# Self-attention loop: retimed K/V group splits on ScalarE and VectorE, and the last PV product moved inside the query projection

A Trainium2 kernel in raw Bass, reviewed for correctness before it was run.

## The reference

~~~python
import numpy as np
import jax
import jax.numpy as jnp
def _softmax(x, axis=-1):
    return jax.nn.softmax(x, axis=axis)
def _gelu(x):
    return jax.nn.gelu(x, approximate=True)
def _silu(x):
    return jax.nn.silu(x)
def _sigmoid(x):
    return jax.nn.sigmoid(x)
def _layernorm(x, axis=-1, eps=1e-05):
    m = jnp.mean(x, axis=axis, keepdims=True)
    v = jnp.var(x, axis=axis, keepdims=True)
    return (x - m) / jnp.sqrt(v + eps)
def _scatter_add(tgt, idx, src, axis=0):
    return tgt.at[idx].add(src)
def _segment_sum(src, seg, n):
    return jax.ops.segment_sum(src, seg, n)
kernel_name = 'mk_decoder_preln_d1_seqx_r8_1fa57f'
def setup_inputs(seed: int=0):
    np.random.seed(seed)
    _w = jnp.asarray
    def _rec_inputs():
        import jax
        import jax.numpy as jnp
        _rk = jax.random.key(seed)
        x = 7.22e-05 + 1 * jax.random.normal(jax.random.fold_in(_rk, 1), (8, 128, 512), jnp.float32)
        _lenS = 128 - jax.random.randint(jax.random.fold_in(_rk, 7), (8,), 0, max(1, 128 // 4) + 1, jnp.int32)
        _lenS2 = 128 - jax.random.randint(jax.random.fold_in(_rk, 8), (8,), 0, max(1, 128 // 4) + 1, jnp.int32)
        _ctx_4096P = jax.random.normal(jax.random.fold_in(_rk, 11), (8, 16, 512), jnp.float32)
        _ctx_4096c = jax.random.dirichlet(jax.random.fold_in(_rk, 511), 0.3 * jnp.ones((16,), jnp.float32), (8, 128))
        _ctx_4096t = jnp.einsum('bsk,bkd->bsd', _ctx_4096c, _ctx_4096P)
        _ctx_4096t = _ctx_4096t * jax.lax.rsqrt(jnp.mean(jnp.square(_ctx_4096t)) + 1e-12) * 0.953939
        ctx_4096 = 4.13588e-05 + 0.999923 * (_ctx_4096t + 0.3 * jax.random.normal(jax.random.fold_in(_rk, 611), (8, 128, 512), jnp.float32))
        _validS = jnp.arange(128)[None, :] < _lenS[:, None]
        _validS2 = jnp.arange(128)[None, :] < _lenS2[:, None]
        _causal = jnp.tril(jnp.ones((128, 128), dtype=bool))
        mask_BxSxS2_bk0 = jnp.logical_not(jnp.broadcast_to(_validS2[:, None, :], (8, 128, 128)))
        return (x, ctx_4096, mask_BxSxS2_bk0)
    x, ctx_4096, mask_BxSxS2_bk0 = _rec_inputs()
    def _L0_attn_setup():
        import jax, jax.numpy as jnp
        import numpy as np
        import math
        DIM, NH, NKV, HD = (512, 32, 8, 128)
        BLOCK, NBLK, TOPK = (32, 128, 16)
        def apply_rope(x, cos, sin):
            b, l, h, d = x.shape
            xr = x.reshape(b, l, h, d // 2, 2)
            xe, xo = (xr[..., 0], xr[..., 1])
            c = cos[None, :, None, :]
            s = sin[None, :, None, :]
            oe = xe * c - xo * s
            oo = xe * s + xo * c
            return jnp.stack([oe, oo], axis=-1).reshape(b, l, h, d)
        key = jax.random.key(seed)
        ks = jax.random.split(key, 8)
        x = jax.random.normal(ks[0], (1, 1, DIM), dtype=jnp.float32)
        start_pos = 512
        inv_freq = 1.0 / 500000.0 ** (np.arange(0, HD, 2, dtype=np.float32) / HD)
        ang = np.float32(start_pos) * inv_freq
        freqs_cos = jnp.asarray(np.cos(ang))[None, :]
        freqs_sin = jnp.asarray(np.sin(ang))[None, :]
        sc = 0.02
        wq = jax.random.normal(ks[1], (NH * HD, DIM), dtype=jnp.float32) * sc
        wk = jax.random.normal(ks[2], (NKV * HD, DIM), dtype=jnp.float32) * sc
        wv = jax.random.normal(ks[3], (NKV * HD, DIM), dtype=jnp.float32) * sc
        wo = jax.random.normal(ks[4], (DIM, NH * HD), dtype=jnp.float32) * sc
        k_cache = jax.random.normal(ks[5], (NBLK, BLOCK, NKV, HD), dtype=jnp.float32)
        v_cache = jax.random.normal(ks[6], (NBLK, BLOCK, NKV, HD), dtype=jnp.float32)
        block_idx = jnp.sort(jax.random.randint(ks[7], (TOPK,), 0, NBLK, dtype=jnp.int32))
        return {'x': x, 'freqs_cos': freqs_cos, 'freqs_sin': freqs_sin, 'wq': wq, 'wk': wk, 'wv': wv, 'wo': wo, 'k_cache': k_cache, 'v_cache': v_cache, 'block_idx': block_idx}
    _L0_attn_all = _L0_attn_setup()
    _L0_attn_in = {k: v for k, v in _L0_attn_all.items() if k in ('freqs_cos', 'freqs_sin', 'wq', 'wk', 'wv', 'wo', 'k_cache', 'v_cache', 'block_idx')}
    del _L0_attn_all
    def _L0_xattn_setup():
        import jax, jax.numpy as jnp
        import numpy as np
        B, LQ, LK, D, H, DH = (2, 128, 128, 512, 32, 128)
        EPS = 1e-05
        def _rmsnorm(x, weight):
            var = jnp.mean(jnp.square(x), axis=-1, keepdims=True)
            return x * jax.lax.rsqrt(var + EPS) * weight
        key = jax.random.key(seed)
        ks = jax.random.split(key, 8)
        scale = 0.02
        return {'hidden_states': jax.random.normal(ks[0], (B, LQ, D), jnp.float32), 'key_value_states': jax.random.normal(ks[1], (B, LK, D), jnp.float32), 'attention_mask': jax.random.randint(ks[2], (B, LQ, LK), 0, 2) > 0, 'position_bias': jax.random.normal(ks[3], (H, LQ, LK), jnp.float32), 'ln_weight': jnp.ones((D,), jnp.float32), 'w_q': jax.random.normal(ks[4], (H * DH, D), jnp.float32) * scale, 'w_k': jax.random.normal(ks[5], (H * DH, D), jnp.float32) * scale, 'w_v': jax.random.normal(ks[6], (H * DH, D), jnp.float32) * scale, 'w_out': jax.random.normal(ks[7], (D, H * DH), jnp.float32) * scale}
    _L0_xattn_all = _L0_xattn_setup()
    _L0_xattn_in = {k: v for k, v in _L0_xattn_all.items() if k in ('position_bias', 'ln_weight', 'w_q', 'w_k', 'w_v', 'w_out')}
    del _L0_xattn_all
    def _L0_ffn_setup():
        import jax, jax.numpy as jnp
        import numpy as np
        D_MODEL = 512
        D_FF = 4 * D_MODEL
        B, S = (2, 256)
        key = jax.random.key(seed)
        kx, k1, kb1, k2, kb2 = jax.random.split(key, 5)
        s1 = 1.0 / np.sqrt(D_MODEL)
        s2 = 1.0 / np.sqrt(D_FF)
        return {'x': jax.random.normal(kx, (B, S, D_MODEL), dtype=jnp.float32), 'W1': jax.random.normal(k1, (D_MODEL, D_FF), dtype=jnp.float32) * s1, 'b1': jax.random.normal(kb1, (D_FF,), dtype=jnp.float32) * 0.01, 'W2': jax.random.normal(k2, (D_FF, D_MODEL), dtype=jnp.float32) * s2, 'b2': jax.random.normal(kb2, (D_MODEL,), dtype=jnp.float32) * 0.01}
    _L0_ffn_all = _L0_ffn_setup()
    _L0_ffn_in = {k: v for k, v in _L0_ffn_all.items() if k in ('W1', 'b1', 'W2', 'b2')}
    del _L0_ffn_all
    return {'x': x, 'ctx_4096': ctx_4096, 'mask_BxSxS2_bk0': mask_BxSxS2_bk0, 'L0_attn_freqs_cos': _L0_attn_in['freqs_cos'], 'L0_attn_freqs_sin': _L0_attn_in['freqs_sin'], 'L0_attn_wq': _L0_attn_in['wq'], 'L0_attn_wk': _L0_attn_in['wk'], 'L0_attn_wv': _L0_attn_in['wv'], 'L0_attn_wo': _L0_attn_in['wo'], 'L0_attn_k_cache': _L0_attn_in['k_cache'], 'L0_attn_v_cache': _L0_attn_in['v_cache'], 'L0_attn_block_idx': _L0_attn_in['block_idx'], 'L0_xattn_position_bias': _L0_xattn_in['position_bias'], 'L0_xattn_ln_weight': _L0_xattn_in['ln_weight'], 'L0_xattn_w_q': _L0_xattn_in['w_q'], 'L0_xattn_w_k': _L0_xattn_in['w_k'], 'L0_xattn_w_v': _L0_xattn_in['w_v'], 'L0_xattn_w_out': _L0_xattn_in['w_out'], 'L0_ffn_W1': _L0_ffn_in['W1'], 'L0_ffn_b1': _L0_ffn_in['b1'], 'L0_ffn_W2': _L0_ffn_in['W2'], 'L0_ffn_b2': _L0_ffn_in['b2']}
def reference(x, ctx_4096, mask_BxSxS2_bk0, L0_attn_freqs_cos, L0_attn_freqs_sin, L0_attn_wq, L0_attn_wk, L0_attn_wv, L0_attn_wo, L0_attn_k_cache, L0_attn_v_cache, L0_attn_block_idx, L0_xattn_position_bias, L0_xattn_ln_weight, L0_xattn_w_q, L0_xattn_w_k, L0_xattn_w_v, L0_xattn_w_out, L0_ffn_W1, L0_ffn_b1, L0_ffn_W2, L0_ffn_b2):
    import jax
    import jax.numpy as jnp
    def _L0_attn_ref(x, freqs_cos, freqs_sin, wq, wk, wv, wo, k_cache, v_cache, block_idx):
        import jax, jax.numpy as jnp
        import numpy as np
        import math
        DIM, NH, NKV, HD = (512, 32, 8, 128)
        BLOCK, NBLK, TOPK = (32, 128, 16)
        def apply_rope(x, cos, sin):
            b, l, h, d = x.shape
            xr = x.reshape(b, l, h, d // 2, 2)
            xe, xo = (xr[..., 0], xr[..., 1])
            c = cos[None, :, None, :]
            s = sin[None, :, None, :]
            oe = xe * c - xo * s
            oo = xe * s + xo * c
            return jnp.stack([oe, oo], axis=-1).reshape(b, l, h, d)
        b, l, _ = x.shape
        n_rep = NH // NKV
        q = (x @ wq.T).reshape(b, l, NH, HD)
        k = (x @ wk.T).reshape(b, l, NKV, HD)
        v = (x @ wv.T).reshape(b, l, NKV, HD)
        q = apply_rope(q, freqs_cos, freqs_sin)
        k = apply_rope(k, freqs_cos, freqs_sin)
        k_sel = k_cache[block_idx].reshape(-1, NKV, HD)
        v_sel = v_cache[block_idx].reshape(-1, NKV, HD)
        k_full = jnp.concatenate([k_sel, k[0]], axis=0)
        v_full = jnp.concatenate([v_sel, v[0]], axis=0)
        k_full = jnp.repeat(k_full.transpose(1, 0, 2)[None], n_rep, axis=1)
        v_full = jnp.repeat(v_full.transpose(1, 0, 2)[None], n_rep, axis=1)
        qh = q.transpose(0, 2, 1, 3)
        scores = jnp.einsum('bhld,bhtd->bhlt', qh, k_full) / math.sqrt(HD)
        attn = jax.nn.softmax(scores, axis=-1)
        out = jnp.einsum('bhlt,bhtd->bhld', attn, v_full)
        out = out.transpose(0, 2, 1, 3).reshape(b, l, NH * HD)
        return out @ wo.T
    def _L0_xattn_ref(hidden_states, key_value_states, attention_mask, position_bias, ln_weight, w_q, w_k, w_v, w_out):
        import jax, jax.numpy as jnp
        import numpy as np
        B, LQ, LK, D, H, DH = (2, 128, 128, 512, 32, 128)
        EPS = 1e-05
        def _rmsnorm(x, weight):
            var = jnp.mean(jnp.square(x), axis=-1, keepdims=True)
            return x * jax.lax.rsqrt(var + EPS) * weight
        x = _rmsnorm(hidden_states, ln_weight)
        b, lq, _ = x.shape
        lk = key_value_states.shape[1]
        h_q = (x @ w_q.T).reshape(b, lq, H, DH)
        h_k = (key_value_states @ w_k.T).reshape(b, lk, H, DH)
        h_v = (key_value_states @ w_v.T).reshape(b, lk, H, DH)
        score = jnp.einsum('bqhd,bkhd->bhqk', h_q, h_k)
        score = score + position_bias[None]
        m = attention_mask[:, None]
        score = jnp.where(m, score, -jnp.inf)
        score = jax.nn.softmax(score, axis=-1)
        score = jnp.where(m, score, 0.0)
        attn = jnp.einsum('bhqk,bkhd->bqhd', score, h_v).reshape(b, lq, H * DH)
        out = attn @ w_out.T
        return hidden_states + out
    def _L0_ffn_ref(x, W1, b1, W2, b2):
        import jax, jax.numpy as jnp
        import numpy as np
        D_MODEL = 512
        D_FF = 4 * D_MODEL
        B, S = (2, 256)
        orig_shape = x.shape
        flat_x = x.reshape(-1, D_MODEL)
        h = jax.nn.gelu(flat_x @ W1 + b1)
        y = h @ W2
        y = jnp.nan_to_num(y, nan=0.0, posinf=0.0, neginf=0.0)
        return y.reshape(orig_shape) + b2
    x = x + _L0_attn_ref(_layernorm(x, axis=-1), L0_attn_freqs_cos, L0_attn_freqs_sin, L0_attn_wq, L0_attn_wk, L0_attn_wv, L0_attn_wo, L0_attn_k_cache, L0_attn_v_cache, L0_attn_block_idx)
    x = x + _L0_xattn_ref(_layernorm(x, axis=-1), ctx_4096, mask_BxSxS2_bk0, L0_xattn_position_bias, L0_xattn_ln_weight, L0_xattn_w_q, L0_xattn_w_k, L0_xattn_w_v, L0_xattn_w_out)
    x = x + _L0_ffn_ref(_layernorm(x, axis=-1), L0_ffn_W1, L0_ffn_b1, L0_ffn_W2, L0_ffn_b2)
    return x
_drawn_inputs = setup_inputs
def setup_inputs(seed=0):
    import zlib
    import numpy as np
    out = dict(_drawn_inputs(seed))
    spreads = {'L0_xattn_ln_weight': (1.0, 0.6)}
    factors = {'L0_attn_freqs_cos': 2.672,
     'L0_attn_freqs_sin': 3.798,
     'L0_attn_wk': 8.0,
     'L0_attn_wv': 5.979,
     'L0_ffn_b1': 36.181,
     'L0_ffn_b2': 25.298,
     'L0_attn_k_cache': 8.0,
     'L0_attn_v_cache': 8.0}
    for name, (base, spread) in spreads.items():
        noise = np.random.default_rng([zlib.crc32(name.encode()), seed]).standard_normal(out[name].shape)
        drawn = base * np.exp(spread * noise) if base else spread * noise
        out[name] = jnp.asarray(drawn.astype(out[name].dtype))
    for name, factor in factors.items():
        out[name] = (out[name] * factor).astype(out[name].dtype)
    return out
~~~

## The kernel before

This version passed the check below.

Parts that the change does not touch are left out, as marked.

~~~python
from contextlib import ExitStack
import concourse.bass as bass
from concourse import mybir
F32 = mybir.dt.float32
F32R = mybir.dt.float32r
U8 = mybir.dt.uint8
I32 = mybir.dt.int32
ALU = mybir.AluOpType
ACT = mybir.ActivationFunctionType
AX_X = mybir.AxisListType.X
P = 128
B, D = 8, 512
C = D // P
TOK = B * P
HALF = TOK // 2
NH, NKV = 32, 8
REP = NH // NKV
TOPK, BLOCK, NBLK = 16, 32, 128
T = TOPK * BLOCK + P
KT = T // P
KB = T // BLOCK
TH = T // 2
FF = 4 * D
NF = FF // P
UNITS = 2 * NH
FUNITS = 2 * NF
SCALE = float(P) ** -0.5
EPS = 1e-5
NEG = -1e30
def decoder_layer(nc, x, ctxT, mask, fcos, fsin, wq, wk, wv, wo, kc, vc, bidx,
                  xbias, lnw, xwq, xwk, xwv, xwo, w1, b1, w2, b2, out):
    with ExitStack() as ctx:
        def sb(stack, name, shape, dt=F32):
            return stack.enter_context(nc.sbuf_tensor(name, shape, dt))
        def pair(stack, name, shape):
            return sb(stack, name + "_hi", shape, F32R), sb(stack, name + "_lo", shape, F32R)
        def sem(name):
            return ctx.enter_context(nc.semaphore(name))
# ... lines 39 to 119 left out
        bank = ctx.enter_context(nc.psum_tensor("bank", [P, 8, 512], F32))
# ... lines 121 to 126 left out
        L = {}
# ... lines 128 to 171 left out
        def _(sp):
# ... lines 173 to 215 left out
            for ch in range(C):
# ... lines 217 to 219 left out
                elif ch >= 2:
                    sp.wait_ge(s_clo, ch - 1)
                sp.dma_start(c_raw[:, ch % 2, :], ctxT[:, ch, :]).then_inc(s_ctx[ch % 2], 16)
            sp.wait_ge(a["S"], LAST1)
            sp.dma_start(xwk_raw[:, 0], xwk[0]).then_inc(s_xraw["k"][0], 16)
# ... lines 225 to 297 left out
        def _(pool):
# ... lines 299 to 307 left out
            def rotate(h, hp, loads):
# ... lines 309 to 320 left out
                return last
            def split_wq(h, hp, loads, first=False):
                rotate(None if first else h, hp, loads).then_inc(a_rot1, 1)
                pool.wait_ge(a_rot1, h + 1)
                g.tensor_tensor(wq_rot[:, :, :], wq_cos[:, :, :], wq_sin[:, :, :], ALU.add).then_inc(a["rot"], 1)
                pool.wait_ge(a["wqhi"], h + 1)
                pool.wait_ge(a["rot"], h + 1)
                g.tensor_tensor(wq_lo[:, hp], wq_rot[:, :, :], wq_hi[:, hp], ALU.subtract).then_inc(a["wqlo"], 1)
            def split_lo(dst, raw, hi, hi_sem, h, lo_sem):
                pool.wait_ge(hi_sem, h + 1)
# ... lines 331 to 407 left out
            for b in range(B):
                pool.wait_ge(f["acc"], 4 * FUNITS - (4 if b < 4 else 0) - 3 + b % 4)
                if b == 0:
                    pool.wait_ge(s_xb, B)
                g.tensor_tensor(ysum[:, b, :], yacc[:, b, :], xacc[:, b, :], ALU.add).then_inc(f["sum"], 1)
        @block.scalar
        def _(act):
# ... lines 415 to 417 left out
            def ln_sqrt(p, cnt):
                tiles = slice(4 * ((cnt - 1) // (2 if p == 2 else 1)), 4 * ((cnt - 1) // (2 if p == 2 else 1)) + 4)
                act.wait_ge(L[p, "stat"], cnt)
                s.activation(nrm[:, 1, tiles], nrm[:, 0, tiles], ACT.Sqrt).then_inc(L[p, "sqrt"], 1)
# ... lines 422 to 437 left out
            def kv_evac(m):
                if m < 2:
                    act.wait_ge(s_ktr, m + 1)
                    for g_ in range(4):
                        last = copy(K_all[:, TOPK:KB, 4 * m + g_, :],
                                    bank[:, 6, g_ * P:(g_ + 1) * P].rearrange("p (b t) -> p b t", t=BLOCK))
                else:
                    act.wait_ge(s_kvmm, m + 1)
                    last = copy(V_all[:, KT - 1, (m - 2) * D:(m - 1) * D], bank[:, 4 + m % 2, :])
                last.then_inc(s_kvev, 1)
            def wq_split(h, hp):
                act.wait_ge(a["rot"], h + 1)
                copy(wq_hi[:, hp], wq_rot[:, :, :]).then_inc(a["wqhi"], 1)
            def raw_split(hi, raw, in_sem, loads, out_sem):
                act.wait_ge(in_sem, loads)
                copy(hi, raw).then_inc(out_sem, 1)
            def kv_group(grp, slot):
                act.wait_ge(s_kcache, 16 * TOPK)
                act.wait_ge(s_vcache, 16 * TOPK)
                copy(K_hi[:, slot].rearrange("p (b t) -> p b t", t=BLOCK), K_all[:, :, grp, :]).then_inc(a["Khi"], 1)
                copy(V_hi[:, slot], V_all[:, :, bass.ds(grp * P, P)] if not isinstance(grp, int)
                     else V_all[:, :, grp * P:(grp + 1) * P]).then_inc(a["Vhi"], 1)
            def exps(n, slot, i):
                act.wait_ge(a["max"], 4 * n + i + 1)
                s.activation(prob[:, slot, i, :].rearrange("p (a t) -> p a t", a=2), S_bank[i % 2], ACT.Exp,
                             bias=negmax[:, slot, i:i + 1], scale=1.0,
                             accum_out=rowsum[:, slot, i:i + 1]).then_inc(a["exp"], 1)
            def q_evac(n, k, cnt):
                act.wait_ge(a["q"], cnt)
                copy(q_hi[:, k], M_bank).then_inc(a["qhi"], 1)
            ln_sqrt(1, 1)
            wq_split(0, 0)
# ... lines 470 to 489 left out
            act.wait_ge(s_kvev, 4)
            kv_group(0, 0)
            for i in range(4):
                exps(0, 0, i)
            def a_step(it, u):
                n, k = it * 8 + u, u % 2
                h, hp = it * 4 + u // 2, (u // 2) % 2
                static = isinstance(n, int)
                more1, more2 = (not static or n + 1 < UNITS), (not static or n + 2 < UNITS)
                if not (static and n == 0):
                    act.wait_ge(a["pv"], n)
                    copy(oT_hi[:, :], O_bank).then_inc(a["oThi"], 1)
                for j in range(KT):
                    if j == 0:
                        if more1:
                            exps(n + 1, 1 - k, 0)
                        if more2:
                            act.wait_ge(a["q"], n + 3)
                            copy(q_hi[:, k], M_bank).then_inc(a["qhi"], 1)
                    if static and n == UNITS - 1 and j == 3:
                        raw_split(xwv_hi[:, :, :], xwv_raw[:, :, :], s_xvraw, 16, c["vwhi"])
                        for h_ in range(2):
                            raw_split(xwk_hi[:, h_], xwk_raw[:, h_], s_xraw["k"][h_], 16, c["kwhi"])
                            raw_split(xwq_hi[:, h_], xwq_raw[:, h_], s_xraw["q"][h_], 16, c["qwhi"])
                    act.wait_ge(a["tr"], KT * n + j + 1)
                    copy(pT_hi[:, j, :], T_bank[j % 2 if k == 0 else (j + 1) % 2]).then_inc(a["pThi"], 1)
                    if 0 < j < 4 and more1:
                        exps(n + 1, 1 - k, j)
                if k == 0 and (not static or h + 2 < NH):
                    wq_split(h + 2, hp)
                if k == 1 and (not static or h + 1 < NH):
                    raw_split(wo_hi[:, 1 - hp], wo_raw[:, 1 - hp], s_woraw[1 - hp],
                              (it * 2 + (u // 2 + 1) // 2 + 1) * 16, a["wohi"])
                if u % 4 == 1 and (not static or n // 4 + 1 < UNITS // 4):
                    kv_group(it + (u // 4 + 1) // 2, (u // 4 + 1) % 2)
                if static and UNITS - 6 <= n < UNITS - 2:
                    ch = n - (UNITS - 6)
                    act.wait_ge(s_ctx[ch % 2], 16 * (ch // 2 + 1))
                    copy(cT_hi[:, ch, :], c_raw[:, ch % 2, :]).then_inc(s_chi, 1)
            a_step(0, 0)
            with act.Fori(0, 7) as it:
                for u in range(1, 9):
                    a_step(it, u)
            for u in range(1, 8):
                a_step(7, u)
            act.wait_ge(a["pv"], UNITS)
            copy(oT_hi[:, :], O_bank).then_inc(a["oThi"], 1)
            def k_evac(n, k, cnt):
                act.wait_ge(c["k"], cnt)
                copy(xk[:, k, :, 0, :], XK_bank.rearrange("p (t n) -> p t n", t=4)).then_inc(c["khi"], 1)
            def xq_evac(n, k, cnt):
                act.wait_ge(c["q"], cnt)
                copy(xq_hi[:, k], XQ_bank).then_inc(c["qhi"], 1)
            def c_exps(n, slot):
                for i in range(4):
                    act.wait_ge(c["max"], n + 1)
                    s.activation(xprob[:, slot, i, :], xscore[:, slot, i, :], ACT.Exp,
                                 bias=negmax[:, slot, i:i + 1], scale=1.0,
                                 accum_out=rowsum[:, slot, i:i + 1]).then_inc(c["exp"], 1)
            def residual(half):
                for b in range(4 * half, 4 * half + 4):
# ... lines 551 to 576 left out
            def c_step(it, u):
                n, k = it * 4 + u, u % 2
                h, hp = it * 2 + u // 2, (u // 2) % 2
                static = isinstance(n, int)
                more1, more2 = (not static or n + 1 < UNITS), (not static or n + 2 < UNITS)
                act.wait_ge(c["tr"], n + 1)
                copy(xpT[:, :, 0, :], XT_bank.rearrange("p (t n) -> p t n", t=4)).then_inc(c["pThi"], 1)
# ... lines 584 to 586 left out
                if vs:
                    vhalf = 1 if u % 4 == 0 else 0
                    cnt = (it + u // 4) * 4 + (2 if vhalf else 4)
                    v_evac(vhalf, 0, cnt + 1)
                if more1:
                    c_exps(n + 1, 1 - k)
                if more2:
                    act.wait_ge(c["q"], n + 3)
                    copy(xq_hi[:, k], XQ_bank).then_inc(c["qhi"], 1)
# ... lines 596 to 600 left out
                copy(xoT_hi[:, k].rearrange("p (t n) -> p t n", t=4), xo[:, 1]).then_inc(c["oThi"], 1)
                if more2:
                    k_evac(n + 2, k, n + 3)
                if k == 0 and (not static or h + 2 < NH):
# ... lines 605 to 653 left out
        def _(dve):
# ... lines 655 to 667 left out
            def ln_stats(half):
                for b in range(4 * half, 4 * half + 4):
                    last = v.bn_stats(stats[:, b, :], xacc[:, b, :])
                link(last)
            def layernorm(p, xn, half, meanwhile=None):
                sl = slice(4 * half, 4 * half + 4)
                cnt = (2 if p == 2 else 1) * half
                for b in range(4 * half, 4 * half + 4):
                    last = v.bn_aggr(meanvar[:, b, :], stats[:, b, :])
                link(last)
                v.tensor_scalar(nrm[:, 0, sl], meanvar[:, sl, 1], EPS, None, ALU.add).then_inc(L[p, "stat"], 1)
                if p == 2:
                    for b in range(4 * half, 4 * half + 4):
                        v.scalar_tensor_tensor(xn[:, b, :], xacc[:, b, :], meanvar[:, b, 0:1], lnw_sb[:, :],
                                               ALU.subtract, ALU.mult).then_inc(s_xl, 1)
                if meanwhile:
                    meanwhile()
                newton(p, cnt + 1, sl, 5)
                if p == 2:
                    link(v.tensor_tensor(nrm[:, 6, sl], nrm[:, 5, sl], nrm[:, 5, sl], ALU.mult))
                    link(v.tensor_tensor(nrm[:, 6, sl], nrm[:, 6, sl], meanvar[:, sl, 1], ALU.mult))
                    v.tensor_scalar(nrm[:, 0, sl], nrm[:, 6, sl], EPS, None, ALU.add).then_inc(L[p, "stat"], 1)
                    newton(p, cnt + 2, sl, 7)
                    v.tensor_scalar(nrm[:, 8, sl], nrm[:, 5, sl], 1.0, None, ALU.add)
                    v.scalar_tensor_tensor(nrm[:, 9, sl], meanvar[:, sl, 0], -1.0, nrm[:, 5, sl],
                                           ALU.mult, ALU.mult)
                    v.tensor_tensor(nrm[:, 6, sl], nrm[:, 5, sl], nrm[:, 7, sl], ALU.mult).then_inc(s_factor, 1)
                else:
                    for b in range(4 * half, 4 * half + 4):
                        v.tensor_scalar(xn[:, b, :], xacc[:, b, :], meanvar[:, b, 0:1],
# ... lines 698 to 706 left out
            link(v.tensor_copy(rope[:, 1, 64:P], rope[:, 1, 0:64]))
            link(v.tensor_scalar(rope[:, 1, 0:64], rope[:, 1, 0:64], -1.0, None, ALU.mult))
            v.tensor_scalar(ropeq[:, :, :], rope[:, :, :], SCALE, None, ALU.mult).then_inc(s_rope, 1)
            for half in range(2):
                for b in range(4 * half, 4 * half + 4):
# ... lines 712 to 718 left out
                v.tensor_tensor(kv_stage[m % 2][1][:, :, :], kv_raw[:, m % 2], kv_stage[m % 2][0][:, :, :],
                                ALU.subtract).then_inc(s_kvlo, 1)
            def k_rope(m):
                dve.wait_ge(s_kvmm, m + 1)
                src = bank[:, 4 + m % 2, :].rearrange("p (g e n) -> p g e n", g=4, e=2)
                t_cos = knew[:, 0, :].rearrange("p (g e n) -> p g e n", g=4, e=2)
                t_sin = knew[:, 1, :].rearrange("p (g e n) -> p g e n", g=4, e=2)
                if m:
                    dve.wait_ge(s_ktr, m)
                for e in range(2):
                    cos = rope[:, 0, e * 64:(e + 1) * 64].unsqueeze(1).to_broadcast([P, 4, 64])
                    sin = rope[:, 1, e * 64:(e + 1) * 64].unsqueeze(1).to_broadcast([P, 4, 64])
                    v.tensor_tensor(t_cos[:, :, e, :], src[:, :, e, :], cos, ALU.mult)
                    last = v.tensor_tensor(t_sin[:, :, e, :], src[:, :, 1 - e, :], sin, ALU.mult)
                link(last)
                v.tensor_tensor(knew[:, 2, :], knew[:, 0, :], knew[:, 1, :], ALU.add).then_inc(s_knew, 1)
            def q_lo_evac(k, cnt):
                dve.wait_ge(a["qhi"], cnt)
                v.tensor_tensor(q_lo[:, k], M_bank, q_hi[:, k], ALU.subtract).then_inc(a["qlo"], 1)
            kv_split(0)
            q_lo_evac(0, 1)
            ln_lo(1, 1)
            kv_split(1)
            q_lo_evac(1, 2)
            for m in range(2, 4):
                k_rope(m - 2)
                kv_split(m)
            def kv_group(grp, slot, cnt):
                dve.wait_ge(a["Khi"], cnt)
                v.tensor_tensor(K_lo[:, slot].rearrange("p (b t) -> p b t", t=BLOCK), K_all[:, :, grp, :],
                                K_hi[:, slot].rearrange("p (b t) -> p b t", t=BLOCK),
                                ALU.subtract).then_inc(a["Klo"], 1)
                dve.wait_ge(a["Vhi"], cnt)
                v.tensor_tensor(V_lo[:, slot], V_all[:, :, bass.ds(grp * P, P)] if not isinstance(grp, int)
                                else V_all[:, :, grp * P:(grp + 1) * P],
                                V_hi[:, slot], ALU.subtract).then_inc(a["Vlo"], 1)
            def maxes(n, slot, i):
                dve.wait_ge(a["S"], 4 * n + i + 1)
                v.tensor_reduce(negmax[:, slot, i:i + 1], S_bank[i % 2], mybir.AxisListType.XY, ALU.max,
                                negate=True).then_inc(a["max"], 1)
            def out_lo(n):
                dve.wait_ge(a["oThi"], n)
                v.tensor_tensor(oT_lo[:, :], O_bank, oT_hi[:, :], ALU.subtract).then_inc(a["oTlo"], 1)
            def accumulate(sems, m, k, half, i, M, cnt):
                dve.wait_ge(sems["wo"], 4 * m + i + 1)
                v.scalar_tensor_tensor(xacc[:, 4 * half + i, :], M, rinv[:, k, i:i + 1],
                                       xacc[:, 4 * half + i, :], ALU.mult, ALU.add).then_inc(sems["y"], 1)
            kv_group(0, 0, 1)
            for i in range(4):
                maxes(0, 0, i)
            def a_step(it, u):
                n, k = it * 8 + u, u % 2
                static = isinstance(n, int)
                more1, more2 = (not static or n + 1 < UNITS), (not static or n + 2 < UNITS)
                first = static and n == 0
                for j in range(KT):
                    if j < 4 and more1:
                        maxes(n + 1, 1 - k, j)
                    if j == 0:
                        if not first:
                            out_lo(n)
                        dve.wait_ge(a["exp"], 4 * n + 4)
                        v.reciprocal(rinv[:, k, :], rowsum[:, k, :]).then_inc(a["rinv"], 1)
                        if more2:
                            dve.wait_ge(a["qhi"], n + 3)
                            v.tensor_tensor(q_lo[:, k], M_bank, q_hi[:, k], ALU.subtract).then_inc(a["qlo"], 1)
                    elif not first:
                        if j == 1:
                            dve.wait_ge(a["rinv"], n)
                        accumulate(a, n - 1, 1 - k, 1 - k, j - 1, M_bank, None)
                    dve.wait_ge(a["pThi"], KT * n + j + 1)
                    v.tensor_tensor(pT_lo[:, j, :], T_bank[j % 2 if k == 0 else (j + 1) % 2], pT_hi[:, j, :],
                                    ALU.subtract).then_inc(a["pTlo"], 1)
                if u % 4 == 1 and (not static or n // 4 + 1 < UNITS // 4):
                    kv_group(it + (u // 4 + 1) // 2, (u // 4 + 1) % 2, it * 2 + u // 4 + 2)
            a_step(0, 0)
            with dve.Fori(0, 7) as it:
                for u in range(1, 9):
                    a_step(it, u)
            for u in range(1, 8):
                a_step(7, u)
            out_lo(UNITS)
            dve.wait_ge(a["rinv"], UNITS)
            dve.wait_ge(a["y"], LAST1 - 4)
            ln_stats(0)
            for i in range(4):
                accumulate(a, UNITS - 1, 1, 1, i, bank[:, i, :], None)
            def v_evac(half, j, cnt):
                dve.wait_ge(c["vhi"], cnt)
                v.tensor_tensor(xV_lo[:, half, 2 * j:2 * j + 2, :], XV_bank.rearrange("p (t n) -> p t n", t=2),
                                xV_hi[:, half, 2 * j:2 * j + 2, :], ALU.subtract).then_inc(c["vlo"], 1)
            def xq_lo_evac(k, cnt):
                dve.wait_ge(c["qhi"], cnt)
                v.tensor_tensor(xq_lo[:, k], XQ_bank, xq_hi[:, k], ALU.subtract).then_inc(c["qlo"], 1)
            def xk_lo_evac(k, cnt):
                dve.wait_ge(c["khi"], cnt)
                v.tensor_tensor(xk[:, k, :, 1, :], XK_bank.rearrange("p (t n) -> p t n", t=4), xk[:, k, :, 0, :],
                                ALU.subtract).then_inc(c["klo"], 1)
            dve.wait_ge(s_lnw, 16)
            layernorm(2, xn2, 0, meanwhile=lambda: v_evac(0, 0, 1))
            dve.wait_ge(a["y"], LAST1)
            ln_stats(1)
# ... lines 821 to 823 left out
            v_evac(1, 0, 3)
            layernorm(2, xn2, 1, meanwhile=lambda: xk_lo_evac(1, 2))
            xq_lo_evac(0, 1)
            ln_lo(2, 1)
            def c_score(n, slot, half):
                dve.wait_ge(c["S"], n + 1)
                dve.wait_ge(c["comb"], n + 1)
                v.tensor_tensor(xscore[:, slot], XS_bank[:, :, 0:P], comb[:, half], ALU.add).then_inc(c_s1, 1)
                dve.wait_ge(c_s1, n + 1)
                v.tensor_tensor(xscore[:, slot], XS_bank[:, :, P:2 * P], xscore[:, slot], ALU.add)\
                 .then_inc(c["score"], 1)
                dve.wait_ge(c["score"], n + 1)
                v.tensor_reduce(negmax[:, slot, :], xscore[:, slot], AX_X, ALU.max, negate=True)\
                 .then_inc(c["max"], 1)
            c_score(0, 0, 0)
# ... lines 839 to 842 left out
            def c_step(it, u):
                n, k = it * 4 + u, u % 2
                static = isinstance(n, int)
                more1, more2 = (not static or n + 1 < UNITS), (not static or n + 2 < UNITS)
                first = static and n == 0
                def acc(i):
                    if not first:
                        accumulate(c, n - 1, 1 - k, 1 - k, i, (XW_last if static and not more2 else XW_bank)[i], None)
                dve.wait_ge(c["pThi"], n + 1)
                v.tensor_tensor(xpT[:, :, 1, :], XT_bank.rearrange("p (t n) -> p t n", t=4), xpT[:, :, 0, :],
                                ALU.subtract).then_inc(c["pTlo"], 1)
                if more1:
                    c_score(n + 1, 1 - k, 1 - k)
                vs = (u % 4 == 0 and not first) or (u % 4 == 3 and more1)
                if vs:
                    vhalf = 1 if u % 4 == 0 else 0
                    cnt = (it + u // 4) * 4 + (2 if vhalf else 4)
                    v_evac(vhalf, 0, cnt + 1)
                if not first:
                    dve.wait_ge(c["rinv"], n)
                acc(0)
# ... lines 864 to 866 left out
                v.reciprocal(rinv[:, k, :], rowsum[:, k, :]).then_inc(c_r1, 1)
                if more2:
                    dve.wait_ge(c["qhi"], n + 3)
                    v.tensor_tensor(xq_lo[:, k], XQ_bank, xq_hi[:, k], ALU.subtract).then_inc(c["qlo"], 1)
# ... lines 871 to 882 left out
                v.tensor_tensor(xoT_lo[:, k].rearrange("p (t n) -> p t n", t=4), xo[:, 1],
                                xoT_hi[:, k].rearrange("p (t n) -> p t n", t=4),
                                ALU.subtract).then_inc(c["oTlo"], 1)
                if more2:
                    xk_lo_evac(k, n + 3)
                if more1:
# ... lines 889 to 900 left out
            def last_outputs():
                for i in range(4):
                    accumulate(c, UNITS - 1, 1, 1, i, bank[:, 4 + i, :], None)
            layernorm(3, xn3, 0, meanwhile=last_outputs)
            dve.wait_ge(c["y"], LAST1)
            ln_stats(1)
            layernorm(3, xn3, 1, meanwhile=lambda: ln_lo(3, 0))
            def h_lo(n, k):
                dve.wait_ge(f["hhi"], n + 1)
# ... lines 910 to 929 left out
            for b in range(B):
                if b % 4 == 0:
                    dve.wait_ge(f["acc"], 4 * FUNITS - (4 if b < 4 else 0))
                v.tensor_scalar(finite[:, b, :], yacc[:, b, :], 0.0, 0.0, ALU.mult, ALU.is_equal)\
                 .then_inc(f["finite"], 1)
# ... lines 935 to 939 left out
        def _(pe):
            t = nc.tensor
            def mm3(dst, w, m, start, stop):
                t.matmul(dst, w[0], m[0], start=start, stop=False)
                t.matmul(dst, w[0], m[1], start=False, stop=False)
                return t.matmul(dst, w[1], m[0], start=False, stop=stop)
            def project(dst, w, act_, cols):
                for ch in range(C):
                    last = mm3(dst, [z[:, ch, :] for z in w], [z[:, ch, cols] for z in act_],
                               ch == 0, ch == C - 1)
                return last
            xT = (xT_hi, xT_lo)
            def ln_transpose(p, xn, half):
                for b in range(4 * half, 4 * half + 4):
                    pe.wait_ge(L[p, "xn"], b + 1)
                    if p < 3 and b >= 4:
                        pe.wait_ge(L[p, "lo"], b - 3)
                    for ch in range(C):
                        last = t.transpose(bank[:, ln_bank(p, b), ch * P:(ch + 1) * P], xn[:, b, ch * P:(ch + 1) * P],
                                           ident[:, :])
                    last.then_inc(L[p, "tr"], 1)
            def spin(i, n):
                for _ in range(n):
                    t.matmul(bank[:, i, 0:P], ident[:, :], ident[:, :], start=True, stop=True)
            pe.wait_ge(s_ident, 1)
            spin(7, 44)
            def k_transpose(m):
                pe.wait_ge(s_knew, m + 1)
                if m:
                    pe.wait_ge(s_kvev, m)
                for g_ in range(4):
                    last = t.transpose(bank[:, 6, g_ * P:(g_ + 1) * P], knew[:, 2, g_ * P:(g_ + 1) * P], ident[:, :])
                last.then_inc(s_ktr, 1)
            def queries(m, h, hp, half):
                pe.wait_ge(a["wqlo"], h + 1)
                project(M_bank, [z[:, hp] for z in (wq_hi, wq_lo)], xT,
                        slice(half * HALF, (half + 1) * HALF)).then_inc(a["q"], 1)
            for half in range(2):
                ln_transpose(1, xn1, half)
                if half:
                    spin(6, 18)
                pe.wait_ge(L[1, "lo"], 4 * half + 4)
                if half:
                    pe.wait_ge(a["qlo"], 1)
                queries(half, 0, 0, half)
            for m in range(4):
                pe.wait_ge(s_kvlo, m + 1)
                if m >= 2:
                    pe.wait_ge(s_knew, m - 1)
                for ch in range(C):
                    last = mm3(bank[:, 4 + m % 2, :], [z[:, ch, 0:P] for z in xT],
                               [z[:, ch, :] for z in kv_stage[m % 2]], ch == 0, ch == C - 1)
                last.then_inc(s_kvmm, 1)
                if m >= 1 and m <= 2:
                    k_transpose(m - 1)
            def scores(n, k, ks, i):
                cols = slice(i * P, (i + 1) * P)
                K = (K_hi, K_lo)
                for j, (w, m) in enumerate(((q_hi, 0), (q_hi, 1), (q_lo, 0))):
                    for hf in range(2):
                        last = t.matmul(S_bank[i % 2][:, hf, :], w[:, k, cols], K[m][:, ks, hf * TH:(hf + 1) * TH],
                                        start=(j == 0), stop=(j == 2))
                last.then_inc(a["S"], 1)
            spin(3, 10)
            pe.wait_ge(a["Klo"], 1)
            for i in range(4):
                if i >= 2:
                    pe.wait_ge(a["exp"], i - 1)
                scores(0, 0, 0, i)
            def a_out(m, hp, i, M):
                last = mm3(M, [z[:, i * P:(i + 1) * P] for z in (oT_hi, oT_lo)],
                           [z[:, hp, :] for z in (wo_hi, wo_lo)], True, True)
                last.then_inc(a["wo"], 1)
            def a_step(it, u):
                n, k = it * 8 + u, u % 2
                h = it * 4 + u // 2
                static = isinstance(n, int)
                more1, more2 = (not static or n + 1 < UNITS), (not static or n + 2 < UNITS)
                first = static and n == 0
                ks = (u // 4) % 2
                for j in range(KT):
                    if j < 4 and more1:
                        if j == 0:
                            pe.wait_ge(a["qlo"], n + 2)
                            if u % 4 == 3:
                                pe.wait_ge(a["Klo"], it * 2 + u // 4 + 2)
                        pe.wait_ge(a["exp"], 4 * n + 4 + j - 1)
                        scores(n + 1, 1 - k, ((u + 1) // 4) % 2, j)
                    if j == 0:
                        if not first:
                            pv(n - 1, 1 - k, ((u - 1) // 4) % 2, KT - 1, it, u - 1)
                        if more2:
                            if first:
                                pe.wait_ge(a["qlo"], 2)
                            elif not static or n > 1:
                                pe.wait_ge(a["y"], 4 * n - 4)
                            queries(n + 2, h + 1, ((u + 2) // 2) % 2, k)
                    if j == 0:
                        pe.wait_ge(a["exp"], 4 * n + 4)
                    if not (first and j < 2):
                        pe.wait_ge(a["pTlo"], KT * n + j - 1)
                    for i in range(4):
                        last = t.transpose(T_bank[j % 2 if k == 0 else (j + 1) % 2][:, i * P:(i + 1) * P],
                                           prob[:, k, i, j * P:(j + 1) * P], ident[:, :])
                    last.then_inc(a["tr"], 1)
                    if j and not first:
                        if j == 1:
                            pe.wait_ge(a["oTlo"], n)
                            pe.wait_ge(a["qlo"], min(n + 3, UNITS) if static else n + 3)
                            if k == 1:
                                pe.wait_ge(a["wolo"], h + 1)
                        else:
                            pe.wait_ge(a["y"], 4 * n - 4 + j - 1)
                        a_out(n - 1, ((u - 1) // 2) % 2, j - 1, M_bank)
                    if j:
                        pv(n, k, ks, j - 1, it, u)
            def pv(n, k, ks, j, it, u):
                if j == 0:
                    if not isinstance(n, int) or n:
                        pe.wait_ge(a["oTlo"], n)
                    if u % 4 == 0:
                        pe.wait_ge(a["Vlo"], it * 2 + u // 4 + 1)
                pe.wait_ge(a["pTlo"], KT * n + j + 1)
                last = mm3(O_bank, [z[:, ks, j, :] for z in (V_hi, V_lo)], [z[:, j, :] for z in (pT_hi, pT_lo)],
                           j == 0, j == KT - 1)
                if j == KT - 1:
# ... lines 1066 to 1078 left out
            def values(half, j, cnt):
                if not isinstance(cnt, int) or cnt > 0:
                    pe.wait_ge(c["vlo"], cnt)
                for tt in range(2):
                    tok = (4 * half + 2 * j + tt) * P
                    for ch in range(C):
                        last = mm3(XV_bank[:, tt * 2 * P:(tt + 1) * 2 * P], [z[:, ch, tok:tok + P] for z in cT],
                                   [z[:, ch, :] for z in (xwv_hi, xwv_lo)], ch == 0, ch == C - 1)
                last.then_inc(c["v"], 1)
            def c_queries(h, hp, half):
                pe.wait_ge(c["qwlo"], h + 1)
                project(XQ_bank, [z[:, hp] for z in (xwq_hi, xwq_lo)], xT,
                        slice(half * HALF, (half + 1) * HALF)).then_inc(c["q"], 1)
            def c_keys(h, hp, half):
                pe.wait_ge(c["kwlo"], h + 1)
                project(XK_bank, [z[:, hp] for z in (xwk_hi, xwk_lo)], cT,
                        slice(half * HALF, (half + 1) * HALF)).then_inc(c["k"], 1)
            def c_scores(n, k):
                pe.wait_ge(c["qlo"], n + 1)
                pe.wait_ge(c["klo"], n + 1)
                for i in range(4):
                    cols = slice(i * P, (i + 1) * P)
                    t.matmul(XS_bank[:, i, :], xq_hi[:, k, cols], xk[:, k, i], start=True, stop=False)
                    last = t.matmul(XS_bank[:, i, :], xq_lo[:, k, cols], xk[:, k, i], start=False, stop=True)
                last.then_inc(c["S"], 1)
            spin(5, 12)
# ... lines 1105 to 1122 left out
            def c_out(k, hp, i, M):
                last = mm3(M, [z[:, k, i * P:(i + 1) * P] for z in (xoT_hi, xoT_lo)],
                           [z[:, hp, :] for z in (xwo_hi, xwo_lo)], True, True)
                last.then_inc(c["wo"], 1)
            def c_step(it, u):
                n, k = it * 4 + u, u % 2
                h, hp = it * 2 + u // 2, (u // 2) % 2
                static = isinstance(n, int)
                more1, more2 = (not static or n + 1 < UNITS), (not static or n + 2 < UNITS)
                first = static and n == 0
                def o(i):
                    if not first:
                        if i == 0:
                            pe.wait_ge(c["oTlo"], n)
                            if k == 1:
                                pe.wait_ge(c["owlo"], h + 1)
                        if static and not more2 and i in (1, 2):
                            pe.wait_ge(*((c["klo"], UNITS) if i == 1 else (c["vlo"], 2 * UNITS // 2)))
                        elif i == 3:
                            pe.wait_ge(c["qlo"], min(n + 3, UNITS) if static else n + 3)
                            if static and not more2:
                                pe.wait_ge(c["y"], 4 * n - 4)
                        elif i or not static or n > 1:
                            pe.wait_ge(c["y"], 4 * n - 4 + i if i else 4 * n - 5)
                        c_out(1 - k, ((u - 1) // 2) % 2, i,
                              (XW_last if static and not more2 else XW_bank)[i])
# ... lines 1149 to 1174 left out
                if u % 4 < 2:
                    pe.wait_ge(c["vlo"], (it + u // 4) * 4 + (2 if u % 4 == 0 else 4))
                for i in range(4):
                    t.matmul(XO_bank[:, i, :], xV_hi[:, k, i, hp * P:(hp + 1) * P], xpT[:, i], start=True, stop=False)
# ... lines 1179 to 1202 left out
            def hidden(n, h, hp, k):
                pe.wait_ge(f["w1lo"], h + 1)
                project(H_bank[k], [z[:, hp] for z in (w1_hi, w1_lo)], xT,
                        slice(k * HALF, (k + 1) * HALF)).then_inc(f["h"], 1)
            hidden(0, 0, 0, 0)
            ln_transpose(3, xn3, 1)
# ... lines 1209 to 1264 left out
def kernel(**inputs):
# ... lines 1266 to 1270 left out
    for name, a in layouts({k: np.asarray(v) for k, v in inputs.items()}).items():
        a = np.ascontiguousarray(a)
        arrays[f"in_{name}"] = a
        args.append(nc.dram_tensor(f"in_{name}", a.shape, mybir.dt.from_np(a.dtype), kind="ExternalInput").ap())
    out = nc.dram_tensor("out_x", (B, P, D), F32, kind="ExternalOutput").ap()
# ... lines 1276 to 1279 left out
~~~

## The change

The change smooths the per-unit pipeline of the self-attention phase. ScalarE rounds the next K/V group one unit earlier, and VectorE spreads the two low-part subtractions over two odd units, K at `u % 4 == 1` and V at `u % 4 == 3`, instead of doing both at the end of one unit. On TensorE the last PV product of the previous unit is issued after the first chunk of the next query projection, so the wait for its transposed probabilities is covered by useful matmuls.

~~~diff
--- before.py
+++ after.py
@@ -519,9 +519,9 @@
                     wq_split(h + 2, hp)
                 if k == 1 and (not static or h + 1 < NH):
                     raw_split(wo_hi[:, 1 - hp], wo_raw[:, 1 - hp], s_woraw[1 - hp],
                               (it * 2 + (u // 2 + 1) // 2 + 1) * 16, a["wohi"])
-                if u % 4 == 1 and (not static or n // 4 + 1 < UNITS // 4):
+                if u % 4 == 0 and (not static or n // 4 + 1 < UNITS // 4):
                     kv_group(it + (u // 4 + 1) // 2, (u // 4 + 1) % 2)
                 if static and UNITS - 6 <= n < UNITS - 2:
                     ch = n - (UNITS - 6)
                     act.wait_ge(s_ctx[ch % 2], 16 * (ch // 2 + 1))
@@ -742,13 +742,14 @@
             q_lo_evac(1, 2)
             for m in range(2, 4):
                 k_rope(m - 2)
                 kv_split(m)
-            def kv_group(grp, slot, cnt):
+            def k_group(grp, slot, cnt):
                 dve.wait_ge(a["Khi"], cnt)
                 v.tensor_tensor(K_lo[:, slot].rearrange("p (b t) -> p b t", t=BLOCK), K_all[:, :, grp, :],
                                 K_hi[:, slot].rearrange("p (b t) -> p b t", t=BLOCK),
                                 ALU.subtract).then_inc(a["Klo"], 1)
+            def v_group(grp, slot, cnt):
                 dve.wait_ge(a["Vhi"], cnt)
                 v.tensor_tensor(V_lo[:, slot], V_all[:, :, bass.ds(grp * P, P)] if not isinstance(grp, int)
                                 else V_all[:, :, grp * P:(grp + 1) * P],
                                 V_hi[:, slot], ALU.subtract).then_inc(a["Vlo"], 1)
@@ -762,9 +763,10 @@
             def accumulate(sems, m, k, half, i, M, cnt):
                 dve.wait_ge(sems["wo"], 4 * m + i + 1)
                 v.scalar_tensor_tensor(xacc[:, 4 * half + i, :], M, rinv[:, k, i:i + 1],
                                        xacc[:, 4 * half + i, :], ALU.mult, ALU.add).then_inc(sems["y"], 1)
-            kv_group(0, 0, 1)
+            k_group(0, 0, 1)
+            v_group(0, 0, 1)
             for i in range(4):
                 maxes(0, 0, i)
             def a_step(it, u):
                 n, k = it * 8 + u, u % 2
@@ -778,8 +780,11 @@
                         if not first:
                             out_lo(n)
                         dve.wait_ge(a["exp"], 4 * n + 4)
                         v.reciprocal(rinv[:, k, :], rowsum[:, k, :]).then_inc(a["rinv"], 1)
+                        if u % 2 == 1 and (not static or n // 4 + 1 < UNITS // 4):
+                            (k_group if u % 4 == 1 else v_group)(it + (u // 4 + 1) // 2, (u // 4 + 1) % 2,
+                                                                 it * 2 + u // 4 + 2)
                         if more2:
                             dve.wait_ge(a["qhi"], n + 3)
                             v.tensor_tensor(q_lo[:, k], M_bank, q_hi[:, k], ALU.subtract).then_inc(a["qlo"], 1)
                     elif not first:
@@ -788,10 +793,8 @@
                         accumulate(a, n - 1, 1 - k, 1 - k, j - 1, M_bank, None)
                     dve.wait_ge(a["pThi"], KT * n + j + 1)
                     v.tensor_tensor(pT_lo[:, j, :], T_bank[j % 2 if k == 0 else (j + 1) % 2], pT_hi[:, j, :],
                                     ALU.subtract).then_inc(a["pTlo"], 1)
-                if u % 4 == 1 and (not static or n // 4 + 1 < UNITS // 4):
-                    kv_group(it + (u // 4 + 1) // 2, (u // 4 + 1) % 2, it * 2 + u // 4 + 2)
             a_step(0, 0)
             with dve.Fori(0, 7) as it:
                 for u in range(1, 9):
                     a_step(it, u)
@@ -969,12 +972,17 @@
                     pe.wait_ge(s_kvev, m)
                 for g_ in range(4):
                     last = t.transpose(bank[:, 6, g_ * P:(g_ + 1) * P], knew[:, 2, g_ * P:(g_ + 1) * P], ident[:, :])
                 last.then_inc(s_ktr, 1)
-            def queries(m, h, hp, half):
+            def queries(m, h, hp, half, meanwhile=None):
                 pe.wait_ge(a["wqlo"], h + 1)
-                project(M_bank, [z[:, hp] for z in (wq_hi, wq_lo)], xT,
-                        slice(half * HALF, (half + 1) * HALF)).then_inc(a["q"], 1)
+                cols = slice(half * HALF, (half + 1) * HALF)
+                for ch in range(C):
+                    last = mm3(M_bank, [z[:, hp, ch, :] for z in (wq_hi, wq_lo)], [z[:, ch, cols] for z in xT],
+                               ch == 0, ch == C - 1)
+                    if ch == 0 and meanwhile:
+                        meanwhile()
+                last.then_inc(a["q"], 1)
             for half in range(2):
                 ln_transpose(1, xn1, half)
                 if half:
                     spin(6, 18)
@@ -1025,16 +1033,18 @@
                                 pe.wait_ge(a["Klo"], it * 2 + u // 4 + 2)
                         pe.wait_ge(a["exp"], 4 * n + 4 + j - 1)
                         scores(n + 1, 1 - k, ((u + 1) // 4) % 2, j)
                     if j == 0:
-                        if not first:
+                        def late_pv():
                             pv(n - 1, 1 - k, ((u - 1) // 4) % 2, KT - 1, it, u - 1)
+                        if not first and not more2:
+                            late_pv()
                         if more2:
                             if first:
                                 pe.wait_ge(a["qlo"], 2)
                             elif not static or n > 1:
                                 pe.wait_ge(a["y"], 4 * n - 4)
-                            queries(n + 2, h + 1, ((u + 2) // 2) % 2, k)
+                            queries(n + 2, h + 1, ((u + 2) // 2) % 2, k, None if first else late_pv)
                     if j == 0:
                         pe.wait_ge(a["exp"], 4 * n + 4)
                     if not (first and j < 2):
                         pe.wait_ge(a["pTlo"], KT * n + j - 1)
~~~

## The check

The check is the build for the chip, then a run in the instruction-level simulator with its race detector on. The run must end, and the outputs must be finite and agree with the reference within bounds. The ways it can end:

A. it passes
B. a data race: two accesses to the same memory (SBUF, PSUM or DRAM) that nothing orders, a PSUM bank conflict among them
C. a semaphore race: a wait that different increments can meet, or an increment or clear that is not ordered with a wait and can change what the wait sees
D. deadlock or hang: instructions wait on each other for ever, whether the build finds the cycle, the simulator stops, or the run times out
E. NaN or inf turns up in an output or on the way
F. wrong values: finite, but they differ from the reference by more than the check allows
G. a read of memory that was never written or still holds another tile's data, or an access out of bounds
H. the build refuses the kernel: no space, an operand or instruction that the hardware rules do not allow, or a check of the builder such as low-precision accumulation
I. the chip stops the program with an error

## The review, before the run

**TensorE reorder.** `queries` now writes chunk 0 to `M_bank`, runs `pv(n-1, …, KT-1)` into `O_bank`, then finishes.
- The open accumulation groups are in different banks. The four S halves, two T banks, O and M account for all eight.
- `pe.wait_ge(a["y"], 4 * n - 4)` still precedes the first write to `M_bank`.
- The `wqlo` wait now precedes the PV product. ScalarE supplies `wq_split(h+1)` at the end of unit 2h-2, so no cycle appears there.
- The inlined indexing `z[:, hp, ch, :]` equals what `project` did. Units 62 and 63, and unit 0, take the right branches.

**ScalarE kv_group at `u % 4 == 0`.**
- Calls are the initial one, n=0, then u=4 and u=8 over seven trips: 16, as before. u=8 gives group it+1, slot 1, which is correct.
- It overwrites the slot last read by unit 4p-1. The unit opens with `act.wait_ge(a["pv"], n)`, so those PV reads are over, and the scores reads ended earlier.

**VectorE counts.**
- `it * 2 + u // 4 + 2` gives 2 at u=1 and 3, and 3 at u=5 and 7.
- TensorE needs `Klo` at u%4==3 and `Vlo` at the next u%4==0. Both increments precede those points.
- The `K_lo`/`V_lo` overwrites are ordered through `Khi`/`Vhi` and `pv`.

**Phase end: the least trusted place.** The last V split moves from the end of unit 57 to unit 59 (it=7, u=3). `Vlo` therefore reaches 16 two units later, and `V_all` is read two units longer.

ScalarE begins the context split at exactly `UNITS - 6`, unit 58, one after the old last split. It does so with `act.wait_ge(s_ctx[ch % 2], …)` and a copy into `cT_hi`.

The sizes suggest why:
- `K_all` and `V_all` are 20 KiB each per partition.
- `cT_hi` and `cT_lo` are 16 KiB each, and `c_raw` is 8 KiB. Both sets come to 40 KiB.
- Among the other buffers live in this phase, these total roughly 150 KiB: xacc 16, xT 32, wq 18, wo 12, split K/V 20, q 8, prob 20, pT 20, oT 4.
- Adding both 40 KiB sets gives about 230 KiB. The Trainium skill's SBUF page leaves about 208 KiB usable.

So the context buffers very probably reuse the K/V cache storage. SP's `c_raw` load must then wait until the caches are dead. The branch before `elif ch >= 2` is left out, but its length fits `ch == 0` with two waits, most naturally `Klo` and `Vlo` at 16. SP is not changed by the diff.

With that wait the engines close a ring:
1. ScalarE at the end of unit 58 waits `s_ctx[0] >= 16`.
2. SP waits `Vlo >= 16` before loading chunk 0. `Vlo` stands at 15.
3. VectorE raises it in unit 59 at j=0, but only after `out_lo(59)`, which does `dve.wait_ge(a["oThi"], 59)`.
4. ScalarE raises `oThi` to 59 at the start of unit 59, behind the wait in step 1.

Formerly `Vlo` reached 16 at the end of VectorE unit 57, needing only `oThi` 57, so the load could finish. K is still safe: its last split is in unit 57.

If SP instead waits on some other progress counter that is reached earlier, the same move makes VectorE read `V_all` in unit 59 while the context load overwrites it. That would be a race. Only if there is no overlap and no `Vlo` wait does the version pass.

**Numerics and shapes.** Operands and arithmetic are unchanged. The dynamic `bass.ds` slices have their old form.

Chances: A 0.15, B 0.11, C 0.01, D 0.69, E 0.01, F 0.01, G 0.01, H 0.01, I 0.00

Forecast: D

## The result

The version deadlocked.

~~~text
DeadlockException: Deadlock detected!
simulate(): machine quiescent with 35 timeline(s) still parked — deadlock:
  core 0 I-1536: parked on SemWait { wait: SyncWait { sync_type: semaphore, id: 175, ant_name: Some("ctx_in0"), wait_mode: sem_ge_imm, wait_value: Some(16), wait_reg: None }, receive_overhead_ns: 8 }
  core 0 I-1538: parked on DeviceAcquire { device: Engine { engine: Activation, component: WAIT_STAGE }, role: OTHER, parts: DeviceParts { mask: 65535, mode: 0 } }
  core 0 I-1540: parked on DeviceAcquire { device: Engine { engine: Activation, component: WAIT_STAGE }, role: OTHER, parts: DeviceParts { mask: 65535, mode: 0 } }
  core 0 I-1542: parked on DeviceAcquire { device: Engine { engine: Activation, component: WAIT_STAGE }, role: OTHER, parts: DeviceParts { mask: 65535, mode: 0 } }
  core 0 I-1544: parked on DeviceAcquire { device: Engine { engine: Activation, component: WAIT_STAGE }, role: OTHER, parts: DeviceParts { mask: 65535, mode: 0 } }
  core 0 I-1546: parked on DeviceAcquire { device: Engine { engine: Activation, component: WAIT_STAGE }, role: OTHER, parts: DeviceParts { mask: 65535, mode: 0 } }
  core 0 I-1548: parked on DeviceAcquire { device: Engine { engine: Activation, component: WAIT_STAGE }, role: OTHER, parts: DeviceParts { mask: 65535, mode: 0 } }
  core 0 I-1550: parked on DeviceAcquire { device: Engine { engine: Activation, component: WAIT_STAGE }, role: OTHER, parts: DeviceParts { mask: 65535, mode: 0 } }
  core 0 I-1552: parked on DeviceAcquire { device: Engine { engine: Activation, component: WAIT_STAGE }, role: OTHER, parts: DeviceParts { mask: 65535, mode: 0 } }
  core 0 I-1554: parked on DeviceAcquire { device: Engine { engine: Activation, component: ISSUE_QUEUE }, role: OTHER, parts: DeviceParts { mask: 65535, mode: 0 } }
  core 0 I-2917: parked on SemWait { wait: SyncWait { sync_type: semaphore, id: 167, ant_name: Some("a_oThi"), wait_mode: sem_ge_imm, wait_value: Some(59), wait_reg: None }, receive_overhead_ns: 7 }
  core 0 I-2919: parked on DeviceAcquire { device: Engine { engine: DVE, component: WAIT_STAGE }, role: OTHER, parts: DeviceParts { mask: 65535, mode: 0 } }
  core 0 I-2921: parked on DeviceAcquire { device: Engine { engine: DVE, component: WAIT_STAGE }, role: OTHER, parts: DeviceParts { mask: 65535, mode: 0 } }
  core 0 I-2923: parked on DeviceAcquire { device: Engine { engine: DVE, component: WAIT_STAGE }, role: OTHER, parts: DeviceParts { mask: 65535, mode: 0 } }
  core 0 I-2925: parked on DeviceAcquire { device: Engine { engine: DVE, component: WAIT_STAGE }, role: OTHER, parts: DeviceParts { mask: 65535, mode: 0 } }
[cut]
~~~

## The repair

A later version passed the same check. Against the failing version:

~~~diff
--- before.py
+++ after.py
@@ -776,20 +776,24 @@
                 for j in range(KT):
                     if j < 4 and more1:
                         maxes(n + 1, 1 - k, j)
                     if j == 0:
                         if not first:
                             out_lo(n)
                         dve.wait_ge(a["exp"], 4 * n + 4)
                         v.reciprocal(rinv[:, k, :], rowsum[:, k, :]).then_inc(a["rinv"], 1)
                         if u % 2 == 1 and (not static or n // 4 + 1 < UNITS // 4):
-                            (k_group if u % 4 == 1 else v_group)(it + (u // 4 + 1) // 2, (u // 4 + 1) % 2,
-                                                                 it * 2 + u // 4 + 2)
+                            pair_ = (it + (u // 4 + 1) // 2, (u // 4 + 1) % 2, it * 2 + u // 4 + 2)
+                            last_ = static and n // 4 + 2 == UNITS // 4
+                            if u % 4 == 1:
+                                k_group(*pair_)
+                            if u % 4 == (1 if last_ else 3):
+                                v_group(*pair_)
                         if more2:
                             dve.wait_ge(a["qhi"], n + 3)
                             v.tensor_tensor(q_lo[:, k], M_bank, q_hi[:, k], ALU.subtract).then_inc(a["qlo"], 1)
                     elif not first:
                         if j == 1:
                             dve.wait_ge(a["rinv"], n)
                         accumulate(a, n - 1, 1 - k, 1 - k, j - 1, M_bank, None)
                     dve.wait_ge(a["pThi"], KT * n + j + 1)
                     v.tensor_tensor(pT_lo[:, j, :], T_bank[j % 2 if k == 0 else (j + 1) % 2], pT_hi[:, j, :],
~~~

## Why

**The two waiters.** The printed part of the tool text names two semaphore waits, each with its engine's later instructions parked behind it.

- The ScalarE instruction waits for `ctx_in0` to reach 16. In the code this is `act.wait_ge(s_ctx[ch % 2], 16 * (ch // 2 + 1))`. The value 16 on buffer 0 fits only `ch = 0`, and `ch = n - (UNITS - 6)` makes that unit 58, at the end of ScalarE's `a_step`.
- The VectorE instruction waits for `a_oThi` to reach 59. This is `dve.wait_ge(a["oThi"], n)` in `out_lo(n)`. The value is an immediate 59, so the unit is 59 (`it = 7`, `u = 3`), in the `j == 0` block.

**Code order on ScalarE.** Unit 58 ends with the context wait. Unit 59 begins with `copy(oT_hi[:, :], O_bank).then_inc(a["oThi"], 1)`. That copy runs once per unit from unit 1, so it brings `oThi` to 59. The increment VectorE needs therefore stands behind the context wait.

**Code order on VectorE.** In unit 59 the `j == 0` block runs `out_lo(n)`, then the reciprocal, then the moved `v_group`. `Vlo` counts 1 from the initial call, then one more at n = 3, 7, …, 59. It stands at 15 after unit 55 and reaches 16 only behind `out_lo(59)`.

**The third side.** `ctx_in0` is raised by SP's load `sp.dma_start(c_raw[:, ch % 2, :], ctxT[:, ch, :])`. The waits before chunk 0 are left out, but the repair settles what the load depends on. It leaves SP and ScalarE alone and only brings the last `Vlo` increment forward, and the kernel then passes. So the load of chunk 0 depends on `Vlo` at 16, directly or through waits that are not shown.

**The ring.** ScalarE waits for SP's load, the load waits for `Vlo` 16, VectorE waits for `oThi` 59, and ScalarE holds that behind its own wait. Before the change the last V split closed unit 57. Of `oThi` it needed no more than 57, which ScalarE raises before the context wait.

**The repair.** The lines that matter are `last_ = static and n // 4 + 2 == UNITS // 4` and `if u % 4 == (1 if last_ else 3):`.

- `last_` is evaluated only in odd units, and it is true in units 57 and 59 (unit 56 runs inside the loop and is not static). The final V split now runs in unit 57, right after the K split, and is skipped in unit 59.
- `Vlo` then reaches 16 behind `out_lo(57)` and no later `out_lo`. `Vhi` 16 is ready by then, because ScalarE's last group split is at n = 56.
- The slot is free: slot 1's V was last read by unit 55's PV, and `oThi` 57 follows the PV of unit 56.

This is a cure. It removes an edge from the ring and weakens no wait.

`pair_` only names the arguments, and `k_group` keeps its place at `u % 4 == 1`. The repair leaves in place ScalarE's move to `u % 4 == 0` and the PV product inside `queries`, and the later version passes with both. Neither one causes the deadlock.

**Not settled.** SP's wait line is not visible, and the tool output is cut before any line for SP. The evidence also does not show whether the wait exists because `c_raw` or `cT_hi` shares storage with `V_all`.

## On a chip

A chip would hang too: two sides of the ring are printed semaphore waits, the third is SP's dependence on `Vlo` as inferred from the repair, and ScalarE and VectorE take their queues strictly in order, so the program itself can never satisfy these waits. This rests on the code, on that inference and on the Trainium skill, whose PSUM page calls these two queues strict FIFO and whose "Debugging Trainium Hangs" lists an unsatisfiable set of semaphore waits as a cause of kernel hangs; no chip run is shown.

## The review in hindsight

The forecast was right, and both parked waits in the tool text match the ring it wrote down. The deciding step was counting the old and new place of the last V split: "The last V split moves from the end of unit 57 to unit 59", set against ScalarE's context wait at the end of unit 58. From there `Vlo` at 15, `out_lo(59)` and the `oThi` copy behind the ScalarE wait followed from printed lines.

The SP wait on `Vlo` was an inference from buffer sizes and from the length of a left-out branch. The review marked it as such and gave the race and the pass their own chances in case it was wrong. The repair supports the dependence on `Vlo`, but the sharing of storage behind it remains unconfirmed.

## What to carry to other kernels

When a producer step moves later in a software pipeline, list every consumer of its semaphore, including the DMA queue that prefetches for the next phase, and recount the last trip by number. A move that is harmless in the steady state can close a ring in the final units, where loads for the next phase begin. For each wait on an in-order engine, check that nothing queued behind it is needed, through any chain of engines, to satisfy it.
